# A change to a kernel

A Trainium2 kernel in raw Bass. Each change is traced through the code before it is run; then its result is given, and at the end why.

## The inputs

The reference program's inputs, by name, type and shape:

~~~text
x: float32 [1024, 512]
src: int32 [17408]
dst: int32 [17408]
L0_gnn_W: float32 [512, 512]
L0_gnn_b: float32 [512]
L0_gnn_diffusion_weights: float32 [4]
L0_ffn_Wg: float32 [512, 64]
L0_ffn_bg: float32 [64]
L0_ffn_W1: float32 [64, 512, 256]
L0_ffn_b1: float32 [64, 256]
L0_ffn_W2: float32 [64, 256, 512]
L0_ffn_b2: float32 [64, 512]
L0_ffn_gamma: float32 [512]
L0_ffn_beta: float32 [512]
L1_gnn_W1: float32 [512, 1024]
L1_gnn_att_src1: float32 [8, 128]
L1_gnn_att_dst1: float32 [8, 128]
L1_gnn_b1: float32 [1024]
L1_gnn_W2: float32 [1024, 512]
L1_gnn_att_src2: float32 [8, 64]
L1_gnn_att_dst2: float32 [8, 64]
L1_gnn_b2: float32 [512]
L1_ffn_Wr: float32 [512, 8]
L1_ffn_br: float32 [8]
L1_ffn_W1: float32 [8, 512, 256]
L1_ffn_b1: float32 [8, 256]
L1_ffn_W2: float32 [8, 256, 512]
L1_ffn_b2: float32 [8, 512]
~~~

## The kernel

This version passes the check below. Parts that the changes do not touch are left out, as marked.

~~~python
from contextlib import ExitStack
import concourse.bass as bass
from concourse import mybir
ALU = mybir.AluOpType
ACT = mybir.ActivationFunctionType
F32 = mybir.dt.float32
F32R = mybir.dt.float32r
BF16 = mybir.dt.bfloat16
F16 = mybir.dt.float16
I32 = mybir.dt.int32
U32 = mybir.dt.uint32
X = mybir.AxisListType.X
RMAX = bass.bass_isa.ReduceOp.max
P = 128
KIB = 1024
NEG = -1.0e30
LN_EPS = 1e-5
NEG_SLOPE = 0.2
def build(nc, ins, out):
    x_d, src_d, dst_d = ins["x"], ins["src"], ins["dst"]
    N, D = x_d.shape
    E = src_d.shape[0]
    NT = N // P
    KD = D // P
# ... lines 25 to 29 left out
    HEADS, CH1 = ins["L1_gnn_att_src1"].shape
# ... lines 31 to 35 left out
    EQ = E // EP
    assert E % EP == 0 and EQ <= P and N == 8 * P
    ctx = ExitStack()
    with ctx:
        used = []
        def sem(name):
            used.append(nc.alloc_semaphore(name))
            return used[-1]
# ... lines 44 to 49 left out
        def place(name, shape, dt, at):
            return nc.alloc_sbuf_tensor_at(name, shape, dt, offset=BASE + at)
# ... lines 52 to 54 left out
        PS = ctx.enter_context(nc.psum_tensor("PS", [P, 8, 512], F32))
        x = place("x_res", [P, NT, D], F32, 0)
        xln = place("xln", [P, NT, D], F32, 16 * KIB)
        xT = place("xT", [P, KD, N], F32, 32 * KIB)
# ... lines 59 to 61 left out
        ident = place("ident", [P, P], F32, 98 * KIB)
        onesb = place("onesb", [P, P], BF16, 98 * KIB + 512)
        before = place("before", [P, P], BF16, 98 * KIB + 768)
        zerob = place("zerob", [P, 512], BF16, 99 * KIB)
# ... lines 66 to 83 left out
        def bcast(v, n):
            return v.rearrange("(o n) -> o n", o=1).to_broadcast([P, n])
# ... lines 86 to 91 left out
        def layernorm(name, src, xln, xT, loaded=None):
# ... lines 93 to 99 left out
                    def link(ins):
                        n[0] += 1
                        ins.then_inc(s_chain, 1)
                        dve.wait_ge(s_chain, n[0])
# ... lines 104 to 159 left out
        rows = place("rows", [1, 6, NT], F32, 206 * KIB + 256)
# ... lines 161 to 177 left out
        with nc.Block() as block:
# ... lines 179 to 187 left out
            def _(pool):
                n = [0]
                def link(ins):
                    n[0] += 1
                    ins.then_inc(s_chp, 1)
                    pool.wait_ge(s_chp, n[0])
# ... lines 194 to 208 left out
                for t in range(NT):
                    own = slice(t * P, (t + 1) * P)
# ... lines 211 to 214 left out
            def _(dve):
                n = [0]
                def link(ins):
                    n[0] += 1
                    ins.then_inc(s_chain, 1)
                    dve.wait_ge(s_chain, n[0])
# ... lines 221 to 258 left out
                def scales():
# ... lines 260 to 265 left out
                    dve.scalar_tensor_tensor(nmr[:], mv[:, :, 0], -1.0, rs[:], ALU.mult, ALU.mult).then_inc(s_rs, 1)
# ... lines 267 to 271 left out
                for t in range(NT):
                    first = dve.value_load(rowi[0:1, 0, t:t + 1], min_val=0, max_val=NT * EQ)
# ... lines 274 to 292 left out
                for i in range(NT):
                    own = slice(i * P, (i + 1) * P)
# ... lines 295 to 304 left out
            def _(act):
                def turned_x(t):
                    act.wait_ge(s_xt, t + 1)
                    act.copy(by_tile(xT, t), PS[:, 4, :].rearrange("p (k n) -> p k n", k=KD)).then_inc(s_xtm, 1)
# ... lines 309 to 316 left out
                for t in range(NT):
                    act.activation(xln[:, t, :], x[:, t, :], ACT.Identity, bias=nmr[:, t:t + 1],
                                   scale=rs[:, t:t + 1]).then_inc(s_norm, 1)
                for t in range(NT):
# ... lines 321 to 323 left out
                    act.activation(mask[:, t, :], PS[:, 2 * (t % 2):2 * (t % 2) + 2, :].rearrange("p a n -> p (a n)"),
                                   ACT.Relu, bias=far[:], scale=NEG).then_inc(s_mask, 1)
# ... lines 326 to 332 left out
                    act.copy(hi_x[:, t, :], PS[:, 5, :]).then_inc(s_hi0, 1)
# ... lines 334 to 339 left out
            def _(pe):
# ... lines 341 to 375 left out
                for t in range(NT):
                    first = pe.value_load(rowi[0:1, 0, t:t + 1], min_val=0, max_val=NT * EQ)
# ... lines 378 to 409 left out
        s_sum, s_cur, s_hi, s_lo, s_acc = (sem("gnn_" + k) for k in ("sum", "cur", "hi", "lo", "acc"))
        s_chain = sem("gnn_chain")
        s_one, s_ln, s_none, s_log = (sem("gnn_" + k) for k in ("one", "ln", "none", "log"))
        with nc.Block() as block:
# ... lines 414 to 439 left out
            def _(act):
                for i in range(1, STEPS + 1):
                    for t in range(NT):
# ... lines 443 to 446 left out
                        act.activation(cur[:, n % 2, :], PS[:, n % 2, :], ACT.Copy,
                                       scale=rinv[:, t:t + 1]).then_inc(s_cur, 1)
# ... lines 449 to 453 left out
                        if i < STEPS:
                            act.copy(hi[(i + 1) % 2][:, t, :], cur[:, n % 2, :]).then_inc(s_hi, 1)
            @block.vector
            def _(dve):
                n_link = [0]
                def link(ins):
                    n_link[0] += 1
                    ins.then_inc(s_chain, 1)
                    dve.wait_ge(s_chain, n_link[0])
                def logs(s):
                    dve.wait_ge(s_ln, s + 1)
                    dve.wait_ge(s_none, s + 1)
                    dve.scalar_tensor_tensor(CT[:, s, :], least1[:, s % 2, :], 1 / (1 - NEG_SLOPE), CT[:, s, :],
                                             ALU.mult, ALU.add).then_inc(s_log, 1)
                for i in range(1, STEPS + 1):
                    for t in range(NT):
# ... lines 470 to 472 left out
                        if i == 1:
                            link(dve.tensor_scalar(acc[:, t, :], hi_x[:, t, :].bitcast(F32), wdiff[:, 0:1], None,
                                                   ALU.mult))
                            own = acc[:, t, :].rearrange("p (k n) -> p k n", k=KD)
# ... lines 477 to 484 left out
                        else:
                            dve.wait_ge(s_hi, n + 1)
                            dve.tensor_tensor(lo[(i + 1) % 2][:, t, :], cur[:, n % 2, :],
                                              hi[(i + 1) % 2][:, t, :].bitcast(F32), ALU.subtract).then_inc(s_lo, 1)
# ... lines 489 to 491 left out
        def routing(name, X0, K, logits_w, bias_d, b2_d, flat, NB, xs, xln, xT, sb, prefetch):
            s_w, s_log, s_logm, s_exp, s_pick = (sem(f"{name}_{k}") for k in ("w", "logits", "moved", "exp", "pick"))
            s_rank, s_pos, s_jt, s_sc, s_behind = (sem(f"{name}_{k}") for k in ("rank", "pos", "jtab", "scattered", "behind"))
            s_chain, s_lead, s_gate = sem(name + "_chain"), sem(name + "_lead"), sem(name + "_gate")
            s_sw = sem(name + "_sw")
            s_tw, s_twm, s_ready = sem(name + "_tw"), sem(name + "_twm"), sem(name + "_ready")
# ... lines 498 to 500 left out
            first, more, off, offo, nbi = sb["first"], sb["more"], sb["off"], sb["offo"], sb["nbi"]
            G, MG, pos, posi, offi = sb["G"], sb["MG"], sb["pos"], sb["posi"], sb["offi"]
            jtab, c0, c1, own, owni, start, starti = (
# ... lines 504 to 507 left out
            with nc.Block() as block:
                @block.sync
                def _(sp):
                    sp.dma_start(wg[:], logits_w.rearrange("(k p) n -> p k n", p=P)).then_inc(s_w, 16)
                    sp.dma_start(bg[:], bcast(bias_d, X0)).then_inc(s_w, 16)
                    sp.dma_start(b2s[:], b2_d).then_inc(s_w, 16)
# ... lines 514 to 526 left out
                def _(pe):
                    pe.wait_ge(s_w, 48)
# ... lines 529 to 542 left out
                    pe.matmul(PS[:, 4, 0:X0], onesb[:], zerob[:, 0:X0], start=True, stop=True).then_inc(s_rank, 1)
# ... lines 544 to 548 left out
                def _(act):
# ... lines 550 to 557 left out
                    act.copy(swT[:], PS[0:X0, 6:8, :].rearrange("p a n -> p (a n)")).then_inc(s_twm, 1)
                @block.vector
                def _(dve):
                    n = [0]
                    def link(ins):
                        n[0] += 1
                        ins.then_inc(s_chain, 1)
                        dve.wait_ge(s_chain, n[0])
                    dve.wait_ge(s_w, 48)
                    for t in range(NT):
# ... lines 568 to 574 left out
                        dve.tensor_scalar(nm[:, t:t + 1], nm[:, t:t + 1], -1.0, None, ALU.mult).then_inc(s_ready, 1)
# ... lines 576 to 641 left out
                    rows = cnt if flat else more
# ... lines 643 to 666 left out
        def router_buffers(tag, X0, K, NB, flat, at, scratch=None):
# ... lines 668 to 680 left out
            for group in (names, passing):
                if group is passing:
                    made["end"] = at
                    at = at if scratch is None else scratch
# ... lines 685 to 698 left out
        def load_weights(sp, W1_d, W2_d, one, j, s_w):
            sp.dma_start(w1r[:, j, :, :], W1_d[one].rearrange("o (k p) h -> p (o k) h", p=P)).then_inc(s_w[j], 16)
            sp.dma_start(w2r[:, j, :, :], W2_d[one].rearrange("o (k p) h -> p (o k) h", p=P)).then_inc(s_w[j], 16)
# ... lines 702 to 720 left out
        def wait(eng, s, v):
            if not isinstance(v, int) or v > 0:
                eng.wait_ge(s, v)
# ... lines 724 to 736 left out
        def attention_vectors(pool):
            s_wc, s_att, s_prod = [sem("v_w0"), sem("v_w1")], sem("v_att"), sem("v_prod")
            parts = [(ins[f"L1_gnn_W{n}"], ins[f"L1_gnn_att_src{n}"], ins[f"L1_gnn_att_dst{n}"], v, k, c)
# ... lines 740 to 746 left out
            for i, (W_d, src, dst, v, k, c) in enumerate(parts):
# ... lines 748 to 757 left out
                for a in range(2):
                    pool.tensor_tensor(prod[:], wc[:, i % 2, :], attc[:, a, :], ALU.mult).then_inc(s_prod, 1)
# ... lines 760 to 774 left out
        def experts(tag, blocks, table, W1_d, W2_d, b1_d, xs, ys, rows, loop, s_w, fetched, owner=None,
# ... lines 776 to 778 left out
            s_clear = sem(tag + "_clear")
# ... lines 780 to 789 left out
            s_xg = [sem(f"{tag}_xg{j}") for j in range(4)]
            s_ys = sem(tag + "_ys")
            s_t, s_tm, s_h, s_hm, s_y, s_ym = (sem(tag + "_" + k) for k in ("t", "tm", "h", "hm", "y", "ym"))
            s_hh, s_hl, s_wh, s_wl = (sem(f"{tag}_{k}") for k in ("hh", "hl", "wh", "wl"))
            s_b1, s_b1t, s_b1m = (sem(tag + "_" + k) for k in ("b1", "b1t", "b1m"))
# ... lines 795 to 798 left out
            with nc.Block() as block:
# ... lines 800 to 806 left out
                def _(sp):
                    sp.dma_start(b1s[0:NX, :], b1_d).then_inc(s_b1, 16)
                    def body(e, g, j, last):
                        wait(sp, s_y, e - 3)
# ... lines 811 to 817 left out
                def _(pe):
                    pe.wait_ge(s_b1, 16)
                    for c in range(HC):
                        mm = pe.transpose(PS[:, 6, c * NX:(c + 1) * NX], b1s[0:NX, c * P:(c + 1) * P],
                                          ident[0:NX, 0:NX])
                    mm.then_inc(s_b1t, 1)
                    def turn(e, g, j):
                        pe.wait_ge(s_xg[j], (g + 1) * (16 if counts is None else 32))
                        wait(pe, s_tm, e - 1)
                        for k in range(KD):
                            mm = pe.transpose(PS[:, j % 2, k * P:(k + 1) * P], xg[:, j, k * P:(k + 1) * P], ident[:])
                        mm.then_inc(s_t, 1)
                    def hidden(e, g, j):
                        pe.wait_ge(s_w[j], (g + 1) * 32)
                        pe.wait_ge(s_tm, e + 1)
                        wait(pe, s_hm, e - 1)
# ... lines 834 to 837 left out
                        mm.then_inc(s_h, 1)
                    def output(e, j):
                        pe.wait_ge(s_hl, e + 1)
                        pe.wait_ge(s_wl, e + 1)
                        wait(pe, s_ym, e - 1)
# ... lines 843 to 857 left out
                def _(act):
                    act.wait_ge(s_b1t, 1)
                    act.copy(b1T[:, :, 0:NX], PS[:, 6, 0:HC * NX].rearrange("p (c e) -> p c e", c=HC)).then_inc(s_b1m, 1)
                    act.wait_ge(s_b1m, 1)
                    def body(e, g, j, last):
                        col = expert(act, e)
                        act.wait_ge(s_h, e + 1)
                        wait(act, s_y, e - 1)
# ... lines 866 to 868 left out
                        a.then_inc(s_hm, 1)
                        act.wait_ge(s_hm, e + 1)
                        act.copy(hTh[:, j % 2, :, :], hT[:, j % 2, :, :]).then_inc(s_hh, 1)
# ... lines 872 to 875 left out
                    def upper(e, g, j):
                        act.wait_ge(s_w[j], (g + 1) * 32)
                        wait(act, s_y, e - 1)
                        act.copy(w2h[:, j % 2, :, :], w2r[:, j, :, :]).then_inc(s_wh, 1)
                    def store(e, j):
                        e = e if isinstance(e, int) else within(act.snap(e), 0, blocks - 1)
                        row = first_row(act, table, e, rows)
                        act.wait_ge(s_ym, e + 1)
                        wait(act, s_ys, 16 * (e + 1))
# ... lines 885 to 891 left out
                def _(dve):
                    def turned(e, j):
                        dve.wait_ge(s_t, e + 1)
                        wait(dve, s_h, e - 1)
                        dve.tensor_copy(xgT[:, j % 2, :, :].rearrange("p k n -> p (k n)"), PS[:, j % 2, :]
                                        ).then_inc(s_tm, 1)
                    def moved(e, g, j):
                        dve.wait_ge(s_y, e + 1)
                        wait(dve, s_ys, 16 * (e - 2))
                        dve.tensor_copy(yo[:, j, :], PS[:, 4 + j % 2, :]).then_inc(s_ym, 1)
                    def lower(e, g, j):
                        dve.wait_ge(s_wh, e + 1)
                        dve.tensor_tensor(w2l[:, j % 2, :, :], w2r[:, j, :, :], w2h[:, j % 2, :, :].bitcast(F32),
                                          ALU.subtract).then_inc(s_wl, 1)
                    turned(0, 0)
                    lower(0, 0, 0)
                    def body(e, g, j, last):
                        if not last:
                            turned(e + 1, (j + 1) % 4)
                        if not (isinstance(e, int) and e == 0):
                            moved(e - 1, g if j else g - 1, (j + 3) % 4)
                        dve.wait_ge(s_hh, e + 1)
                        dve.tensor_tensor(hTl[:, j % 2, :, :], hT[:, j % 2, :, :], hTh[:, j % 2, :, :].bitcast(F32),
                                          ALU.subtract).then_inc(s_hl, 1)
# ... lines 916 to 918 left out
                    moved(blocks - 1, (blocks - 1) // 4, (blocks - 1) % 4)
        phase()
        experts("x0", NX0, offi, ins["L0_ffn_W1"], ins["L0_ffn_W2"], ins["L0_ffn_b1"], xs_dram[0], ys_dram[0],
# ... lines 922 to 925 left out
        s_next, s_w, s_xg, s_ys = (sem("x1_" + k) for k in ("next", "w", "xg", "ys"))
        s_t, s_tm, s_h, s_hm, s_y, s_ym = (sem("x1_" + k) for k in ("t", "tm", "h", "hm", "y", "ym"))
        with nc.Block() as block:
            def each(eng, body):
                more = eng.value_load(owni[0:1, NO0:NO0 + 1], min_val=0, max_val=NO0)
                with eng.If(more > 0):
                    with eng.Fori(0, more) as j:
                        eng.wait_ge(s_next, j + 1)
                        body(j)
            @block.sync
            def _(sp):
                def body(j):
# ... lines 938 to 940 left out
                    sp.dma_start(w1r[:, 0, :, :], ins["L0_ffn_W1"][bass.ds(e, 1)].rearrange(
                        "o (k p) h -> p (o k) h", p=P)).then_inc(s_w, 16)
                    sp.dma_start(w2r[:, 0, :, :], ins["L0_ffn_W2"][bass.ds(e, 1)].rearrange(
                        "o (k p) h -> p (o k) h", p=P)).then_inc(s_w, 16)
# ... lines 945 to 951 left out
            def _(pe):
                def body(j):
                    pe.wait_ge(s_xg, (j + 1) * 16)
                    for k in range(KD):
                        mm = pe.transpose(PS[:, 0, k * P:(k + 1) * P], xg[:, 0, k * P:(k + 1) * P], ident[:])
                    mm.then_inc(s_t, 1)
                    pe.wait_ge(s_w, (j + 1) * 32)
# ... lines 959 to 963 left out
                    mm.then_inc(s_h, 1)
                    pe.wait_ge(s_hm, j + 1)
# ... lines 966 to 971 left out
            def _(act):
                def body(j):
                    e = act.value_load(owni[0:1, bass.ds(j, 1)], min_val=0, max_val=NX0 - 1)
                    act.wait_ge(s_h, j + 1)
# ... lines 976 to 978 left out
                    a.then_inc(s_hm, 1)
# ... lines 980 to 994 left out
        s_yb, s_gb = [sem(f"c0_yb{j}") for j in range(4)], sem("c0_gb")
        s_bias, s_sum, s_stat, s_sqrt, s_chain = (sem("c0_" + k) for k in ("bias", "sum", "stat", "sqrt", "chain"))
        s_scale, s_norm, s_beta, s_scaled = (sem("c0_" + k) for k in ("scale", "norm", "beta", "scaled"))
        with nc.Block() as block:
            @block.sync
            def _(sp):
                sp.dma_start(gamma[:], bcast(ins["L0_ffn_gamma"], D)).then_inc(s_gb, 16)
                sp.dma_start(beta[:], bcast(ins["L0_ffn_beta"], D)).then_inc(s_gb, 16)
# ... lines 1003 to 1021 left out
            def _(act):
# ... lines 1023 to 1025 left out
                for t in range(NT):
                    act.activation(o0[:, t, :], o0[:, t, :], ACT.Identity, bias=shift[:, t:t + 1],
                                   scale=rs[:, t:t + 1]).then_inc(s_norm, 1)
            @block.vector
            def _(dve):
                n = [0]
                def link(ins):
                    n[0] += 1
                    ins.then_inc(s_chain, 1)
                    dve.wait_ge(s_chain, n[0])
                top = r0["top"]
                for t in range(NT):
# ... lines 1038 to 1040 left out
                    link(dve.scalar_tensor_tensor(o0[:, t, :], yb[:, t % 4, 0, :], top[:, t, 0:1], o0[:, t, :],
                                                  ALU.mult, ALU.add))
                    dve.scalar_tensor_tensor(o0[:, t, :], yb[:, t % 4, 1, :], top[:, t, 1:2], o0[:, t, :],
                                             ALU.mult, ALU.add).then_inc(s_sum, 1)
# ... lines 1045 to 1051 left out
                link(dve.tensor_tensor(tq[:], tq[:], ve[:], ALU.mult))
                link(dve.tensor_tensor(tq[:], tq[:], sq[:], ALU.add))
                link(dve.tensor_scalar(tq[:], tq[:], 0.5, None, ALU.mult))
                link(dve.reciprocal(rs[:], tq[:]))
                dve.scalar_tensor_tensor(shift[:], mv[:, :, 0], -1.0, rs[:], ALU.mult, ALU.mult).then_inc(s_scale, 1)
                dve.wait_ge(s_gb, 32)
                dve.wait_ge(s_beta, NT)
                for t in range(NT + 1):
                    if t < NT:
                        dve.wait_ge(s_norm, t + 1)
                        dve.tensor_tensor(o0[:, t, :], o0[:, t, :], gamma[:], ALU.mult).then_inc(s_scaled, 1)
                    if t:
                        dve.wait_ge(s_scaled, t)
                        last = dve.tensor_tensor(x[:, t - 1, :], x[:, t - 1, :], o0[:, t - 1, :], ALU.add)
                link(last)
        x2T = place("x2T", [P, KF, N], F32, 16 * KIB)
        ab = place("ab", [P, NT, 2 * HEADS], F32, 96 * KIB + 768)
        as02 = place("as02", [P, NT, HEADS], F32, 97 * KIB + 256)
        b1T2 = place("b1T2", [P, HEADS], F32, 97 * KIB + 512)
        dn = place("dn", [P, 12], F32, 97 * KIB + 544)
        rd = place("rd", [P, 12], F32, 97 * KIB + 608)
# ... lines 1073 to 1082 stand in the diff
        adb = place("adb", [P, 2, N], F32, 185 * KIB)
        qb = place("qb", [P, 2, N], F32, 193 * KIB)
        o1 = place("o1", [P, 9, CH1], F32, 201 * KIB)
        def wide(first_bank):
            return PS[:, first_bank:first_bank + 2, :].rearrange("p a n -> p (a n)")
        def attend(tag, KI, CH, xT, W, W_d, v, h, bias_d, adr, qdr, final):
            F = HEADS * CH
            FH = F // 2
            PER = min(512 // (CH + 1), 4)
# ... lines 1092 to 1109 stand in the diff
            s_bias, s_relu, s_sum, s_all, s_exp, s_O, s_ev, s_tr, s_xm, s_chain = (
                sem(f"{tag}_{k}") for k in ("bias", "relu", "sum", "scores", "exp", "O", "ev", "tr", "xm", "chain"))
            s_oT, s_z, s_ze, s_ln = (sem(f"{tag}_{k}") for k in ("oT", "z", "ze", "ln"))
            with nc.Block() as block:
                @block.sync
                def _(sp):
                    for half in range(2):
                        sp.dma_start(W[half][:], W_d.rearrange(
                            "(k p) n -> p k n", p=P)[:, :, half * FH:(half + 1) * FH]).then_inc(s_w[half], 16)
                    if not final:
                        with nc.allow_non_contiguous_dma(reason="one value per head and partition"):
                            sp.dma_start(b1T2[:], bias_d.rearrange("(h c) -> c h", c=CH)).then_inc(s_bias, 16)
                    sp.wait_ge(s_am, 1)
                    sp.dma_start(adr, aTs[:]).then_inc(s_row, 16)
                    sp.wait_ge(s_row, 16)
# ... lines 1125 to 1157 stand in the diff
                    def exp(k):
                        hd, s = k // NT, k % NT
                        act.wait_ge(s_all, k + 1)
                        wait(act, s_O, k - PR + 1)
                        act.activation(PT[:, k % PR, :], am[:, k % RING, :], ACT.Exp, bias=as02[:, s, hd:hd + 1],
                                       scale=1 - NEG_SLOPE).then_inc(s_exp, 1)
                    def moved(hd):
                        act.wait_ge(s_O, NT * hd + NT)
                        wait(act, s_tr, hd)
                        act.copy(oT[:], PS[0:CH + 1, 0:2, :].rearrange("p a n -> p (a n)")).then_inc(s_oT, 1)
                    def out(hd, half):
# ... lines 1169 to 1194 stand in the diff
                        if not final and s == 1 and hd >= 2:
                            out(hd - 2, 1)
                    if not final:
                        out(HEADS - 2, 1)
                        out(HEADS - 1, 0)
                        out(HEADS - 1, 1)
                    else:
                        moved(HEADS - 1)
# ... lines 1203 to 1205 left out
                                           accum_out=sq[:, t:t + 1]).then_inc(s_ze, 1)
                            act.wait_ge(s_ze, t + 1)
                        act.activation(ve[:], sq[:], ACT.Ln).then_inc(s_ln, 1)
                @block.vector
                def _(dve):
                    def link(ins, n, s=s_chain):
                        ins.then_inc(s, 1)
                        dve.wait_ge(s, n)
# ... lines 1214 to 1231 stand in the diff
                        dve.tensor_tensor(am[:, k % RING, :], RELU, am[:, k % RING, :], ALU.add).then_inc(s_all, 1)
                    def normed(hd):
                        if final:
                            dve.wait_ge(s_tr, hd + 1)
                        else:
                            dve.wait_ge(s_O, NT * hd + NT)
                        bank = 2 if final else 0
                        O = PS[:, bank:bank + NBK, 0:PER * (CH + 1)].rearrange("p b (t c) -> p b t c", c=CH + 1)
                        link(dve.tensor_scalar(dn[:, 0:NBK * PER].rearrange("p (b t) -> p b t", t=PER), O[:, :, :, CH],
                                               1e-16, None, ALU.add), 2 * hd + 1)
                        link(dve.reciprocal(rd[:, 0:NBK * PER], dn[:, 0:NBK * PER]), 2 * hd + 2)
                        scale = rd[:, 0:NBK * PER].rearrange("p (b t) -> p b t", t=PER).unsqueeze(3).to_broadcast(
                            [P, NBK, PER, CH])
                        if final:
                            dst = zo[:, :, hd * CH:(hd + 1) * CH]
# ... lines 1247 to 1276 stand in the diff
                            n += 2
                            link(dve.tensor_tensor(zo[:, t, :], zo[:, t, :], bias[:], ALU.add), n - 1)
                            link(dve.tensor_reduce(dn[:, 0:1], zo[:, t, :], X, ALU.max), n)
                            dve.tensor_scalar(nmt[:, t:t + 1], dn[:, 0:1], -1.0, None, ALU.mult).then_inc(s_z, 1)
                            dve.wait_ge(s_z, t + 1)
                        dve.wait_ge(s_ln, 1)
                        link(dve.tensor_tensor(ve[:], ve[:], nmt[:], ALU.subtract), n + 1)
                        for t in range(NT):
                            last = dve.scalar_tensor_tensor(x[:, t, :], zo[:, t, :], ve[:, t:t + 1], x[:, t, :],
                                                            ALU.subtract, ALU.add)
                        link(last, n + 2)
                @block.tensor
                def _(pe):
                    for half in range(2):
                        for k in range(KI):
                            mm = pe.matmul(PS[0:2 * HEADS, 4 + half, :], v[:, k, :], xT[:, k, half * 512:(half + 1) * 512],
                                           start=(k == 0), stop=(k == KI - 1))
                    mm.then_inc(s_a, 1)
                    pe.wait_ge(s_am, 1)
                    for t in range(NT):
                        mm = pe.transpose(PS[:, 3, t * 2 * HEADS:(t + 1) * 2 * HEADS], aTs[:, t * P:(t + 1) * P],
                                          ident[0:2 * HEADS, 0:2 * HEADS])
# ... lines 1299 to 1328 stand in the diff
                                           PT[:, (NT * hd + s) % PR, half * 512:(half + 1) * 512], start=(s == 0),
                                           stop=(s == NT - 1))
                        mm.then_inc(s_O, 1)
# ... lines 1332 to 1384 stand in the diff
        W1t = [place(f"W1t{j}", [P, KD, F1 // 2], F32, at * KIB) for j, at in ((0, 16), (1, 177))]
        phase()
        attend("a1", KD, CH1, xT, W1t, ins["L1_gnn_W1"], v1, h1, ins["L1_gnn_b1"], a_dram[0], q_dram[0], False)
        h2 = place("h2", [P, NT, HEADS, CH2 + 1], F32, 112 * KIB)
        W2t = [place(f"W2t{j}", [P, KF, HEADS * CH2 // 2], F32, at * KIB) for j, at in ((0, 129), (1, 177))]
        phase()
        attend("a2", KF, CH2, x2T, W2t, ins["L1_gnn_W2"], v2, h2, ins["L1_gnn_b2"], a_dram[1], q_dram[1], True)
# ... lines 1392 to 1398 left out
        routing("rt1", NX1, 1, ins["L1_ffn_Wr"], ins["L1_ffn_br"], ins["L1_ffn_b2"], True, NB1,
                xs_dram[1], xln3, xT3, r1, lambda sp: None)
        def straight(eng, body):
# ... lines 1402 to 1404 left out
        experts("x2", NB1, r1["starti"], ins["L1_ffn_W1"], ins["L1_ffn_W2"], ins["L1_ffn_b1"], xs_dram[1],
# ... lines 1406 to 1408 left out
        s_zb, s_bias, s_sum, s_add, s_out = [sem(f"f_zb{t}") for t in range(NT)], sem("f_bias"), sem("f_sum"), sem("f_add"), sem("f_out")
        with nc.Block() as block:
# ... lines 1411 to 1427 left out
            def _(dve):
                for t in range(NT):
# ... lines 1430 to 1433 left out
                    dve.scalar_tensor_tensor(x[:, t, :], zb[:, t, :], r1["gate"][:, t:t + 1], x[:, t, :],
                                             ALU.mult, ALU.add).then_inc(s_add, 1)
_NAMES = ["x", "src", "dst", "L0_gnn_W", "L0_gnn_b", "L0_gnn_diffusion_weights", "L0_ffn_Wg", "L0_ffn_bg",
# ... lines 1437 to 1453 left out
~~~

## The check

Each version is built for the chip and then run in the instruction-level simulator with its race detector on. The run must end, and the outputs must be finite and agree with the reference within bounds. A version can fail by a data race, a semaphore race, a deadlock, NaN or inf, wrong values, a read of memory that it has not written, or a refusal by the build. The simulator fills memory that was never written with NaN and refuses most reads of bytes that still belong to an earlier tile.

## Change 1, to the kernel above

~~~diff
--- before.py
+++ after.py
@@ -1073,10 +1073,14 @@
         spare = place("spare", [P, HEADS], F32, 97 * KIB + 672)
         mrow = place("mrow", [P, 2, NT], F32, 97 * KIB + 704)
         zx = place("zx", [P, NT], F32, 97 * KIB + 768)
+        zy = place("zy", [P, NT], F32, 97 * KIB + 864)
         q4 = place("q4", [P, 2, NT], F32, 97 * KIB + 800)
         RING = 4
         PR = 4
         aTs = place("aTs", [2 * HEADS, N], F32, 102 * KIB)
+        a3 = place("a3", [P, N], BF16, 110 * KIB)
+        sel = place("sel", [P, 2 * HEADS], BF16, 97 * KIB + 832)
+        A3 = 64 + 2 * HEADS
         masked = place("masked", [P, N], F32, 106 * KIB)
         am = place("am", [P, RING, N], F32, 145 * KIB)
         PT = place("PT", [P, PR, N], F32, 161 * KIB)
@@ -1092,18 +1096,43 @@
             NBK = -(-NT // PER)
             SLOPE = 1 / NEG_SLOPE
             PAIRS = HEADS * NT
+            EVS = 1 if final else NBK
             RELU, ASB = wide(4), wide(6)
-            H_AFTER = {(0, 1): 0, (0, 3): 1, (0, 5): 2, (1, 1): 3, (1, 5): 4, (2, 1): 5, (2, 5): 6, (3, 1): 7}
-            H_MOVED = {(0, 4): 0, (0, 6): 1, (1, 0): 2, (1, 4): 3, (2, 0): 4, (2, 4): 5, (3, 0): 6, (3, 4): 7}
-            MAXED = {2: (0,), 3: (1,), 4: (2,), 5: (3,), 6: (4,), 7: (5, 6)}
+            H0 = 6
+            H_AFTER = dict(zip(((0, 1), (0, 3), (1, 1), (1, 5), (2, 1), (2, 5), (3, 5), (4, 1), (4, 5), (5, 1)),
+                               range(H0, 2 * NT)))
+            H_MOVED = {(hd + (s + 3) // NT, (s + 3) % NT): i for (hd, s), i in H_AFTER.items()}
+            def h_units(hd, s):
+                if hd < HEADS // 2:
+                    return s + 1
+                return NT + (hd - HEADS // 2) // 2 * (NT // 2) + s // 2 + 1
+            EARLY = 5
+            FIRST = {0: ((1, 5),), 1: ((1, 6),), 2: ((1, 7),), 3: ((2, 0), (2, 1)), 4: ((2, 2), (2, 3)),
+                     5: ((2, 4), (2, 5)), 6: ((2, 6), (2, 7)), 7: ((3, 0),)}
+            LATER = ({0: (1,), 1: (2,), 2: (3,), 3: (4,), 5: (5, 6), 6: (7,)} if final else
+                     {1: (1,), 2: (2,), 3: (3,), 4: (4, 5), 5: (6,), 6: (7,)})
+            def maxima(hd, s):
+                if hd == 0:
+                    return FIRST[s]
+                if s == NT - 1:
+                    return ((hd + 3, 0),) if hd + 3 < HEADS else ()
+                return tuple((hd + 2, t) for t in LATER.get(s, ())) if hd + 2 < HEADS else ()
+            A_ROW = {1: 2, **{8 * (hd - 3) + 5: hd for hd in range(3, HEADS)}}
+            Q_AFTER = {4: 1, 7: 2, **{NT * (hd - 1): hd for hd in range(3, HEADS)}}
             def h_before(hd, s):
-                return sum(at < (hd, s) for at in H_AFTER)
+                return H0 + sum(at < (hd, s) for at in H_AFTER)
             if final:
                 bias = place(tag + "_bias", [P, F], F32, 16 * KIB)
                 zo = place(tag + "_zo", [P, NT, F], F32, 129 * KIB)
                 zt = place(tag + "_zt", [P, 2, F], F32, 18 * KIB)
                 oT = place(tag + "_oT", [CH + 1, N], F32, 201 * KIB)
-            s_in, s_w = [sem(f"{tag}_rows{j}") for j in range(2)], [sem(f"{tag}_w{j}") for j in range(2)]
+            s_ad, s_qb = [sem(f"{tag}_ad{j}") for j in range(2)], [sem(f"{tag}_qb{j}") for j in range(2)]
+            s_w = [sem(f"{tag}_w{j}") for j in range(2)]
+            s_q0, s_q0m = sem(tag + "_q0"), sem(tag + "_q0_moved")
+            s_sel, s_high, s_rest, s_mid, s_last, s_a3 = (
+                sem(f"{tag}_{k}") for k in ("sel", "a_high", "a_rest", "a_mid", "a_last", "a_parts"))
+            rest = place(tag + "_rest", [2 * HEADS, N], F32, 157 * KIB)
+            mid = place(tag + "_mid", [2 * HEADS, N], BF16, 173 * KIB)
             s_a, s_am, s_row, s_b, s_bm, s_h, s_hm, s_ones, s_as, s_max, s_q, s_qc, s_qrow = (
                 sem(f"{tag}_{k}") for k in ("a", "am", "row", "b", "bm", "h", "hm", "ones", "as", "max", "q", "qc",
                                             "qrow"))
@@ -1125,33 +1154,62 @@
                     for hd in range(HEADS):
                         if hd >= 2:
                             sp.wait_ge(s_exp, NT * (hd - 1))
-                        sp.dma_start(adb[:, hd % 2, :], bcast(adr[HEADS + hd], N)).then_inc(s_in[hd % 2], 16)
-                        sp.wait_ge(s_q, hd + 1)
-                        with nc.allow_non_contiguous_dma(reason="one value per tile and partition"):
-                            sp.dma_start(qdr[hd].rearrange("(t p) -> p t", p=P), q4[:, hd % 2, :]).then_inc(s_qrow, 16)
-                        sp.wait_ge(s_qrow, 16 * (hd + 1))
-                        sp.dma_start(qb[:, hd % 2, :], bcast(qdr[hd], N)).then_inc(s_in[hd % 2], 16)
+                        sp.dma_start(adb[:, hd % 2, :], bcast(adr[HEADS + hd], N)).then_inc(s_ad[hd % 2], 16)
+                        if hd:
+                            sp.wait_ge(s_q, hd + 1)
+                            with nc.allow_non_contiguous_dma(reason="one value per tile and partition"):
+                                sp.dma_start(qdr[hd].rearrange("(t p) -> p t", p=P), q4[:, hd % 2, :]
+                                             ).then_inc(s_qrow, 16)
+                            sp.wait_ge(s_qrow, 16 * hd)
+                            sp.dma_start(qb[:, hd % 2, :], bcast(qdr[hd], N)).then_inc(s_qb[hd % 2], 16)
                         if final and hd == 4:
                             sp.wait_ge(s_hm, 2 * NT)
                             sp.dma_start(bias[:], bcast(bias_d, F)).then_inc(s_bias, 16)
-                def rows_in(eng, hd):
-                    eng.wait_ge(s_in[hd % 2], (hd // 2 + 1) * 32)
                 @block.gpsimd
                 def _(pool):
+                    def link(ins, n, s=s_qc):
+                        ins.then_inc(s, 1)
+                        pool.wait_ge(s, n)
+                    def q(hd):
+                        pool.wait_ge(s_max, NT * hd + NT)
+                        a_dst = ab[:, :, HEADS + hd:HEADS + hd + 1].rearrange("p t o -> p (t o)")
+                        link(pool.tensor_tensor(zx[:], mrow[:, hd % 2, :], a_dst, ALU.add), 4 * hd + 1)
+                        link(pool.tensor_scalar(zy[:], zx[:], 0.0, SLOPE - 1, ALU.max, ALU.mult), 4 * hd + 2)
+                        link(pool.tensor_tensor(zx[:], zx[:], zy[:], ALU.add), 4 * hd + 3)
+                        link(pool.tensor_tensor(zx[:], a_dst, zx[:], ALU.subtract), 4 * hd + 4)
+                        wait(pool, s_qrow, 16 * (hd - 2))
+                        pool.tensor_scalar(q4[:, hd % 2, :], zx[:], 1 / (SLOPE - 1), None, ALU.mult).then_inc(s_q, 1)
                     pool.memset(h[:, :, :, CH:CH + 1], 1.0).then_inc(s_ones, 1)
+                    pool.memset(a3[:], 0.0)
+                    pool.memset(sel[:], 0.0).then_inc(s_sel, 1)
+                    pool.wait_ge(s_sel, 1)
+                    for at in (0, 32, 64):
+                        own = slice(at, at + 2 * HEADS)
+                        pool.tensor_copy(sel[own, :], ident[own, own])
+                    pool.wait_ge(s_high, 1)
+                    pool.tensor_tensor(rest[:], aTs[:], a3[0:2 * HEADS, :], ALU.subtract).then_inc(s_rest, 1)
+                    pool.wait_ge(s_mid, 1)
+                    pool.tensor_tensor(rest[:], rest[:], mid[:], ALU.subtract).then_inc(s_last, 1)
+                    pool.wait_ge(s_bm, 1)
+                    q(0)
+                    pool.wait_ge(s_a3, 1)
                     for k in range(PAIRS):
                         hd, s = k // NT, k % NT
-                        if s == 0:
-                            rows_in(pool, hd)
+                        if k == 0:
+                            pool.wait_ge(s_q0m, 1)
+                        elif s == 0:
+                            pool.wait_ge(s_qb[hd % 2], 16 * (hd // 2 + hd % 2))
                         wait(pool, s_exp, k - RING + 1)
                         pool.tensor_tensor(am[:, k % RING, :], CT[:, s, :], qb[:, hd % 2, :], ALU.add
                                            ).then_inc(s_sum, 1)
+                        if k in Q_AFTER:
+                            q(Q_AFTER[k])
                 @block.scalar
                 def _(act):
                     def relu(k):
                         hd, s = k // NT, k % NT
                         if s == 0:
-                            rows_in(act, hd)
+                            act.wait_ge(s_ad[hd % 2], 16 * (hd // 2 + 1))
                         wait(act, s_all, k)
                         act.activation(RELU, adb[:, hd % 2, :], ACT.Relu, bias=ab[:, s, hd:hd + 1]
                                        ).then_inc(s_relu, 1)
@@ -1169,26 +1227,47 @@
                         act.wait_ge(s_tr, 2 * hd + half + 1)
                         act.activation(x2T[:, hd, half * 512:(half + 1) * 512], PS[:, 3, :], ACT.Relu,
                                        bias=b1T2[:, hd:hd + 1]).then_inc(s_xm, 1)
-                    def h_moved(half, t, bank):
-                        act.wait_ge(s_h, half * NT + t + 1)
-                        act.copy(h[:, t, half * HEADS // 2:(half + 1) * HEADS // 2, 0:CH],
-                                 PS[:, bank, 0:FH].rearrange("p (h c) -> p h c", c=CH)).then_inc(s_hm, 1)
+                    def h_moved(i, bank):
+                        act.wait_ge(s_h, i + 1)
+                        if i < NT:
+                            act.copy(h[:, i, 0:HEADS // 2, 0:CH],
+                                     PS[:, bank, 0:FH].rearrange("p (h c) -> p h c", c=CH)).then_inc(s_hm, 1)
+                            return
+                        quarter, t = (i - NT) // (NT // 2), (i - NT) % (NT // 2) * 2
+                        first = HEADS // 2 + 2 * quarter
+                        act.copy(h[:, t:t + 2, first:first + 2, 0:CH],
+                                 PS[:, bank, 0:FH].rearrange("p (t h c) -> p t h c", h=2, c=CH)).then_inc(s_hm, 1)
                     act.wait_ge(s_a, 1)
                     act.copy(aTs[:], PS[0:2 * HEADS, 4:6, :].rearrange("p a n -> p (a n)")).then_inc(s_am, 1)
-                    for t in range(NT):
-                        h_moved(0, t, t % 2)
+                    act.wait_ge(s_am, 1)
+                    act.wait_ge(s_sel, 1)
+                    act.copy(a3[0:2 * HEADS, :], aTs[:]).then_inc(s_high, 1)
+                    h_moved(0, 0)
+                    act.wait_ge(s_rest, 1)
+                    act.copy(mid[:], rest[:]).then_inc(s_mid, 1)
+                    h_moved(1, 1)
+                    act.wait_ge(s_mid, 1)
+                    act.copy(a3[32:32 + 2 * HEADS, :], mid[:])
+                    act.wait_ge(s_last, 1)
+                    act.copy(a3[64:64 + 2 * HEADS, :], rest[:]).then_inc(s_a3, 1)
+                    for i in range(2, H0 - 2):
+                        h_moved(i, i % 2)
+                    act.wait_ge(s_q0, 1)
+                    act.copy(qb[:, 0, :], PS[:, 2:4, :].rearrange("p a n -> p (a n)")).then_inc(s_q0m, 1)
                     if not final:
                         act.wait_ge(s_bias, 16)
                     act.wait_ge(s_bm, 2)
                     relu(0)
+                    for i in range(H0 - 2, H0):
+                        h_moved(i, i % 2)
                     for k in range(PAIRS):
                         hd, s = k // NT, k % NT
                         if k + 1 < PAIRS:
                             relu(k + 1)
                         exp(k)
                         if (hd, s) in H_MOVED:
-                            h_moved(1, H_MOVED[hd, s], 3)
-                        if final and s == 1 and hd:
+                            h_moved(H_MOVED[hd, s], 3)
+                        if final and s == 0 and hd:
                             moved(hd - 1)
                         if not final and s == 6 and hd:
                             out(hd - 1, 0)
@@ -1214,18 +1293,11 @@
                     def maxed(hd, t):
                         if t == 0:
                             dve.wait_ge(s_as, hd + 1)
+                            wait(dve, s_q, hd - 1)
                         wait(dve, s_max, NT * hd + t)
                         dve.memset(spare[:, t:t + 1], 0.0)
                         dve.tensor_tensor_reduce(masked[:], ASB, mask[:, t, :], 1.0, -3.0e38, ALU.subtract, ALU.max,
                                                  mrow[:, hd % 2, t:t + 1]).then_inc(s_max, 1)
-                    def q(hd):
-                        dve.wait_ge(s_max, NT * hd + NT)
-                        a_dst = ab[:, :, HEADS + hd:HEADS + hd + 1].rearrange("p t o -> p (t o)")
-                        link(dve.tensor_tensor(zx[:], mrow[:, hd % 2, :], a_dst, ALU.add), 3 * hd + 1, s_qc)
-                        link(dve.scalar_tensor_tensor(zx[:], zx[:], SLOPE, zx[:], ALU.mult, ALU.max), 3 * hd + 2, s_qc)
-                        link(dve.tensor_tensor(zx[:], a_dst, zx[:], ALU.subtract), 3 * hd + 3, s_qc)
-                        wait(dve, s_qrow, 16 * (hd - 1))
-                        dve.tensor_scalar(q4[:, hd % 2, :], zx[:], 1 / (SLOPE - 1), None, ALU.mult).then_inc(s_q, 1)
                     def counted(k):
                         dve.wait_ge(s_sum, k + 1)
                         dve.wait_ge(s_relu, k + 1)
@@ -1247,30 +1319,31 @@
                         else:
                             wait(dve, s_tr, 2 * hd)
                             dst = o1[:, 0:NBK * PER, :]
-                        dve.tensor_tensor(dst.rearrange("p (b t) c -> p b t c", t=PER), O[:, :, :, 0:CH], scale,
-                                          ALU.mult).then_inc(s_ev, 1)
+                        dst = dst.rearrange("p (b t) c -> p b t c", t=PER)
+                        if final:
+                            dve.tensor_tensor(dst, O[:, :, :, 0:CH], scale, ALU.mult).then_inc(s_ev, 1)
+                        else:
+                            for b in range(NBK):
+                                dve.tensor_tensor(dst[:, b, :, :], O[:, b, :, 0:CH], scale[:, b, :, :], ALU.mult
+                                                  ).then_inc(s_ev, 1)
                     dve.wait_ge(s_b, 1)
                     dve.tensor_copy(ab[:].rearrange("p t h -> p (t h)"), PS[:, 3, 0:NT * 2 * HEADS]).then_inc(s_bm, 1)
                     dve.wait_ge(s_bm, 1)
                     dve.tensor_scalar(as02[:], ab[:, :, 0:HEADS], NEG_SLOPE, None, ALU.mult).then_inc(s_bm, 1)
-                    for hd in range(2):
-                        for t in range(NT):
-                            maxed(hd, t)
-                        q(hd)
+                    for t in range(NT):
+                        maxed(0, t)
+                    for t in range(EARLY):
+                        maxed(1, t)
                     for k in range(PAIRS):
                         hd, s = k // NT, k % NT
                         counted(k)
-                        if s == 0 and hd and hd + 1 < HEADS:
-                            maxed(hd + 1, NT - 1)
-                            q(hd + 1)
-                        if hd and s == (4 if final else 1):
+                        if hd and s == (4 if final else 0):
                             normed(hd - 1)
-                        if hd + 2 < HEADS:
-                            for t in MAXED.get(s, ()):
-                                maxed(hd + 2, t)
+                        for ahead, t in maxima(hd, s):
+                            maxed(ahead, t)
                     normed(HEADS - 1)
                     if final:
-                        dve.wait_ge(s_ev, HEADS)
+                        dve.wait_ge(s_ev, HEADS * EVS)
                         dve.wait_ge(s_bias, 16)
                         n = 2 * HEADS
                         for t in range(NT):
@@ -1299,30 +1372,45 @@
                     mm.then_inc(s_b, 1)
                     def a_row(hd):
                         wait(pe, s_max, NT * hd)
+                        if hd >= 2:
+                            pe.wait_ge(s_a3, 1)
+                            for half in range(2):
+                                mm = pe.matmul(PS[:, 6 + half, :], sel[0:A3, hd:hd + 1].to_broadcast([A3, P]),
+                                               a3[0:A3, half * 512:(half + 1) * 512], start=True, stop=True)
+                            mm.then_inc(s_as, 1)
+                            return
                         for half in range(2):
                             mm = pe.matmul(PS[:, 6 + half, :], ident[0:2 * HEADS, hd:hd + 1].to_broadcast([2 * HEADS, P]),
                                            aTs[:, half * 512:(half + 1) * 512], start=True, stop=True)
                         mm.then_inc(s_as, 1)
-                    def h_tile(half, t, bank):
-                        for k in range(KI):
-                            mm = pe.matmul(PS[:, bank, 0:FH], xT[:, k, t * P:(t + 1) * P],
-                                           W[half][:, k, :], start=(k == 0), stop=(k == KI - 1))
+                    def h_tile(i, bank):
+                        FQ = FH // 2
+                        quarter, t = (i - NT) // (NT // 2), (i - NT) % (NT // 2) * 2
+                        parts = ([(i, 0, slice(0, FH), slice(0, FH))] if i < NT else
+                                 [(t + n, 1, slice(quarter * FQ, (quarter + 1) * FQ), slice(n * FQ, (n + 1) * FQ))
+                                  for n in range(2)])
+                        for tile, half, columns_in, columns_out in parts:
+                            for k in range(KI):
+                                mm = pe.matmul(PS[:, bank, columns_out], xT[:, k, tile * P:(tile + 1) * P],
+                                               W[half][:, k, columns_in], start=(k == 0), stop=(k == KI - 1))
                         mm.then_inc(s_h, 1)
+                    def h_ready(hd, s):
+                        pe.wait_ge(s_hm, h_units(hd, s))
                     def gather(hd, s):
-                        if s == 0:
-                            wait(pe, s_ev, hd)
-                            for b in range(NBK):
-                                pe.matmul(PS[:, b, 0:PER * (CH + 1)], onesb[:], zerob[:, 0:PER * (CH + 1)],
-                                          start=True, stop=False)
+                        h_ready(hd, s)
                         pe.wait_ge(s_exp, NT * hd + s + 1)
                         for d in range(NT):
+                            if s == 0 and d % PER == 0:
+                                wait(pe, s_ev, NBK * (hd - 1) + d // PER + 1)
                             mm = pe.matmul(PS[:, d // PER, (d % PER) * (CH + 1):(d % PER + 1) * (CH + 1)],
-                                           PT[:, (NT * hd + s) % PR, d * P:(d + 1) * P], h[:, s, hd, :], start=False,
+                                           PT[:, (NT * hd + s) % PR, d * P:(d + 1) * P], h[:, s, hd, :],
+                                           start=(s == 0 and d % PER == 0),
                                            stop=(s == NT - 1 and d in (NT - 1, *range(PER - 1, NT, PER))))
                         mm.then_inc(s_O, 1)
                     def columns(hd, s):
                         if s == 0:
                             wait(pe, s_oT, hd)
+                        h_ready(hd, s)
                         pe.wait_ge(s_exp, NT * hd + s + 1)
                         for half in range(2):
                             mm = pe.matmul(PS[0:CH + 1, half, :], h[:, s, hd, :],
@@ -1332,53 +1420,60 @@
                     def rows(hd, moved):
                         pe.wait_ge(s_oT, hd + 1)
                         wait(pe, s_ev, hd)
-                        wait(pe, s_hm, NT + moved)
+                        wait(pe, s_hm, moved)
                         for d in range(NT):
                             mm = pe.transpose(PS[:, 2 + d // PER, (d % PER) * (CH + 1):(d % PER + 1) * (CH + 1)],
                                               oT[:, d * P:(d + 1) * P], ident[0:CH + 1, 0:CH + 1])
                         mm.then_inc(s_tr, 1)
                     def turned(hd, half, moved):
-                        pe.wait_ge(s_ev, hd + 1)
+                        pe.wait_ge(s_ev, EVS * (hd + 1))
                         wait(pe, s_xm, 2 * hd + half)
-                        pe.wait_ge(s_hm, NT + moved)
+                        pe.wait_ge(s_hm, moved)
                         for d in range(NT // 2):
                             mm = pe.transpose(PS[:, 3, d * P:(d + 1) * P], o1[:, half * NT // 2 + d, :], ident[:])
                         mm.then_inc(s_tr, 1)
+                    def q_row(hd):
+                        pe.wait_ge(s_q, hd + 1)
+                        pe.wait_ge(s_bm, 1)
+                        for t in range(NT):
+                            mm = pe.matmul(PS[:, 2 + t // 4, (t % 4) * P:(t % 4 + 1) * P],
+                                           q4[:, hd % 2, t:t + 1].to_broadcast([P, P]), ident[:], start=True, stop=True)
+                        mm.then_inc(s_q0, 1)
                     a_row(0)
                     pe.wait_ge(s_w[0], 16)
-                    for t in range(NT):
-                        wait(pe, s_hm, t - 1)
-                        h_tile(0, t, t % 2)
-                        if t == 4:
+                    for i in range(H0):
+                        wait(pe, s_hm, i - 1)
+                        h_tile(i, i % 2)
+                        if i == H0 - 3:
                             a_row(1)
+                            q_row(0)
                     pe.wait_ge(s_w[1], 16)
-                    pe.wait_ge(s_hm, NT)
+                    pe.wait_ge(s_hm, H0)
+                    pe.wait_ge(s_q0m, 1)
                     pe.wait_ge(s_ones, 1)
-                    pe.wait_ge(s_bm, 1)
                     turns = 0
                     for k in range(PAIRS):
                         hd, s = k // NT, k % NT
-                        if s == 0 and hd + 2 < HEADS:
-                            a_row(hd + 2)
+                        if k in A_ROW:
+                            a_row(A_ROW[k])
                         columns(hd, s) if final else gather(hd, s)
                         if (hd, s) in H_AFTER:
-                            t = H_AFTER[hd, s]
-                            wait(pe, s_hm, NT + t)
+                            wait(pe, s_hm, H_AFTER[hd, s])
                             if final:
                                 wait(pe, s_ev, hd if s > 2 else hd - 1)
                             else:
                                 wait(pe, s_xm, turns)
-                            h_tile(1, t, 3)
+                            h_tile(H_AFTER[hd, s], 3)
                         if final and s == 2 and hd:
                             rows(hd - 1, h_before(hd, s))
                         if not final and s in (3, 7) and hd:
                             turned(hd - 1, s // 7, h_before(hd, s))
                             turns += 1
                     if final:
-                        rows(HEADS - 1, NT)
+                        rows(HEADS - 1, 2 * NT)
                     else:
-                        turned(HEADS - 1, 0, NT)
-                        turned(HEADS - 1, 1, NT)
+                        turned(HEADS - 1, 0, 2 * NT)
+                        turned(HEADS - 1, 1, 2 * NT)
         phase()
         layernorm("ln2", x, xln, xT)
         h1 = place("h1", [P, NT, HEADS, CH1 + 1], F32, 112 * KIB)
~~~

### Trace

1. Hunks in order.
- Placement: `zy`, `a3` and `sel` are added, with `A3 = 64 + 2 * HEADS`.
- Schedule: `H_AFTER` and `H_MOVED` are rewritten; `FIRST`, `LATER`, `A_ROW` and `Q_AFTER` are new. Semaphores `s_ad`, `s_qb`, `s_q0`, `s_q0m`, `s_sel`, `s_high` to `s_a3` are added, with buffers `rest` and `mid`.
- sync: head 0 no longer takes its `qb` row through DRAM.
- gpsimd: `q(hd)` moves here, along with the split of `aTs` into bf16 parts in `a3`.
- scalar: the `a3` copies, the `qb` slot 0 copy from PSUM banks 2 and 3, and `h_moved` by unit.
- vector: `maxed` order, and `normed` per bank.
- tensor: `a_row` from `sel` and `a3`, `h_tile` by unit, `gather` without the zeroing matmul, and `q_row`.

2. HEADS from the map. `ab` runs from 96 KiB+768 to `as02` at 97 KiB+256, which is 512 bytes = NT(8) × 2·HEADS × 4, so HEADS = 8. Offsets from 97 KiB:
- `spare` 672–704, `mrow` 704–768, `zx` 768–800.
- `q4 [P, 2, NT]` F32 is 64 bytes, at 800–864. Slot 0 is 800–832 and slot 1 is 832–864.
- `sel [P, 16]` BF16 is 32 bytes at `97 * KIB + 832`, so 832–864.
- `zy` 864–896.
`sel` therefore lies exactly on `q4[:, 1, :]`. Are the two lifetimes disjoint? Step 3 follows this.

3. Writers of slot 1: `pool.tensor_scalar(q4[:, hd % 2, :], ...)` for hd = 1, 3, 5, 7. `Q_AFTER = {4: 1, 7: 2, ...}` puts q(1) after Pool's sum of pair 4. Readers of `sel`: `a_row(hd)` for hd >= 2, and `A_ROW = {1: 2, 5: 3, 13: 4, ...}`. So `sel` is live to a_row(7) at pair 37, well past q(1).

Order of q(1) against a_row(2):
- a_row(2) waits for `s_max` 16 (`wait(pe, s_max, NT * hd)`) and `s_a3`.
- q(1) waits for `s_max` NT·1+NT = 16, then its own `s_qc` links; `wait(pool, s_qrow, -16)` is no wait. Before it, pair 4's sum waits for `s_exp` 1.
- `s_exp` 1 comes from exp(0), which needs nothing of a_row(2). `s_as` 3 is awaited only by `maxed(2, 0)` on Vector, after counted(3).
- Does q(1) wait on anything after a_row(2)? Pool's earlier sums need only `s_q0m` and exp(0). PE's read of `sel` and Pool's write to the same bytes are both released by `s_max` 16, with nothing between. They are unordered.

4. The later `sel` reads. a_row(3) waits for `s_max` 24. `FIRST[6]` gives (2,6) and (2,7) after counted(6), which waits for `s_sum` 7, and Pool's sum of pair 6 comes after q(1). So a_row(3) always reads `sel` after q(1) overwrote it: column 3 is then the upper half of `q4[:, 1, 1]`, not a unit selector. Rows of heads 3 onwards are corrupted on every schedule. How far that moves the outputs depends on the softmax shift, since q is a per-destination offset. An extreme offset could overflow or underflow.

5. Other placements.
- `a3` takes 110–112 KiB, between `masked` (106–110) and h at 112.
- `rest` at 157–161 overlies `am` slot 3 (145+12). Its last read carries `s_a3`, and Pool runs `pool.wait_ge(s_a3, 1)` before its first `am` write.
- `mid` at 173–175 overlies `PT` slot 3. exp(3) waits for `s_all`, which depends on Pool after `s_a3`. Both close.

6. Set-up of `sel` and `a3`. The partition starts 0, 32 and 64 are quadrant starts. The copies into `sel` precede `s_last`, `s_a3` follows `s_last`, and PE waits for `s_a3`. The first fill is ordered; `a3` rows 16–31 and 48–63 are zeroed by the memset. Operands `sel` and `a3` are both bf16, K = 80.

7. `q_row(0)`: out[m, n] = `q4[n, t]`, into banks 2 and 3. Bank 3 was read by Vector's `ab` copy, and `pe.wait_ge(s_bm, 1)` covers it. The Scalar copy gives `s_q0m`, which PE awaits before the pair loop. It reads slot 0 only, clear of `sel`.

8. `gather` without the zeroing. CH1 is taken as 128 from `W1t` and `x2T` sizes, so PER = 3 and NBK = 3. The ninth slot of bank 2 is no longer written by `gather`, yet `normed` reads `O[:, :, :, CH]` over nine. Is it NaN? `q_row` filled all 512 columns of bank 2, so finite values stand there, and the ninth slot of `o1` is not used by `turned` (d to 7). Starting on d % PER == 0 clears the bank's bits, by the Trainium skill's PSUM page; later d then overwrite. The waits `NBK * (hd - 1) + d // PER + 1` match three `s_ev` increments per head. This closes.

9. Deadlock samples.
- First: PE at i = 3 waits for `s_max` 8 and `s_q` 1; Vector needs `s_as` 1, and Pool needs `s_bm` and its own part of the split, which needs unit 0. It advances.
- Middle: turned(0,1) at (1,7) waits for `s_hm` 10. Unit 9 moves at (2,0) after exp(16), which needs `s_O` 13; PE has reached 16. `maxed(5, 0)` after counted(23) waits for `s_q` 4 from q(4) after pair 24, whose sum needs `s_exp` 21. It advances.
- Last: units 8–15 end at (5,1), before heads 6 and 7 need them, and before out(4, 0) overwrites `xT` at 32 KiB. No cycle appears.

10. `s_qb` counts. Head 1 needs 16 on slot 1, head 2 needs 16 on slot 0, and head 3 needs 32 on slot 1; the DMA increments agree. `q` waits for `s_qrow` 16·(hd-2), which matches one DMA less since head 0 sends none. `maxed` of head hd+2 waits for `s_q` hd+1 before reusing `mrow`. These close.

11. Weighing. The shared bytes of `sel` and `q4[:, 1, :]` are the fault. Its first encounter is a_row(2) on PE against q(1) on Pool, with no ordering in either direction, in the first `attend`. The corrupted selectors of heads 3 onwards come later. The forecast is a data race.

Verdict before the run: it fails with a data race (chance of passing: 3 in 100).

### Result

The version failed with a data race.

~~~text
RaceCondition: Single-core race (core 0)
WRITE(q4_6466) without proper synchronization with prior op READ(sel_6469) which is PE instruction #2261, but this WRITE is only synchronized with PE instructions through #2251.
Prior Instruction I-7845 :  PE Matmult out=[dt.float32@PS_set+3584:[[4096, 128], [1, 512]]] in=[dt.bfloat16@a3_6468_set+512:[[1024, 80], [1, 512]], dt.bfloat16@sel_6469_set+2:[[16, 80], [0, 128]]] start_tensor_calc=True stop_tensor_calc=True tile_size=(128, 128) tile_position=(0, 0)  update:S[a1_as]++1
Current Instruction I-6696 :  PL TensorScalarPtr wait:S[a1_qc]>=8 out=[dt.float32@q4_6466_set+8:[[16, 128], [1, 8]]] in=[dt.float32@zx_6464_set:[[8, 128], [1, 8]], 0.25] op0=AluOpType.mult reverse0=False op1=AluOpType.bypass reverse1=False apply_transpose=False is_tensor_scalar_addr=False is_scalar_tensor_tensor=False is_tensor_tensor_scan=False negate_second_output=False  update:S[a1_q]++1
~~~

## Trying a fix

Steps 2 and 3 found it: `sel_6469_set+2` is PE's a_row(2) read in #2261, `q4_6466_set+8` is Pool's q(1) write, synchronized only through #2251. `sel` needs its own bytes; 896 to 928 follow `zy`. Separately, Sync's `hd == 4` wait would deadlock the second `attend`.

~~~diff
--- before.py
+++ after.py
@@ -1080,5 +1080,5 @@
         aTs = place("aTs", [2 * HEADS, N], F32, 102 * KIB)
         a3 = place("a3", [P, N], BF16, 110 * KIB)
-        sel = place("sel", [P, 2 * HEADS], BF16, 97 * KIB + 832)
+        sel = place("sel", [P, 2 * HEADS], BF16, 97 * KIB + 896)
         A3 = 64 + 2 * HEADS
         masked = place("masked", [P, N], F32, 106 * KIB)
@@ -1163,5 +1163,5 @@
                             sp.wait_ge(s_qrow, 16 * hd)
                             sp.dma_start(qb[:, hd % 2, :], bcast(qdr[hd], N)).then_inc(s_qb[hd % 2], 16)
-                        if final and hd == 4:
+                        if final and hd == 6:
                             sp.wait_ge(s_hm, 2 * NT)
                             sp.dma_start(bias[:], bcast(bias_d, F)).then_inc(s_bias, 16)
~~~

At 896 `sel` touches neither `q4` nor `zy` and ends before `ident`; a left-out placement there is the main risk. With `hd == 4`, Sync awaits `s_hm` 16, given after exp(44), while relu(40) awaits head 5's `adb` from Sync. At `hd == 6` the rows of heads 5 and 6 are already issued, and head 7's row waits for `s_exp` 48 anyway. A pass is likely, short of a hidden third fault. Chance of passing: 87 in 100.

The patched version passed the check.

The run confirms that both edits together remove the race and let the check finish, in the simulator and not on a chip. The patch cures the overlap; the bytes at 896 were free as far as the printed lines show, a guess at the left-out ones. The hunk `hd == 6` was not tested alone. It gives up the earlier `bias` load. By the code, `hd == 5` would also come after head 5's rows.

## Why change 1 failed

The rule comes from the Trainium skill's architecture page: engines run independently and only semaphores order them. Before the change no other printed buffer lay on the bytes of `q4`, so no order between PE and Pool was needed there.

A chip would be harmed: even if a_row(2) won, a_row(3) would read q values as selectors.

By the code, a second rule also applies: an in-order queue must not wait for a count whose producer needs that queue's later work. Before, the last unit moved at (3, 4), ahead of head 5.

The trace in hindsight. The forecast was right. Steps 2 and 3 decided it.

Step 9 is false twice. "`s_q` 4 from q(4) after pair 24, whose sum needs `s_exp` 21": the fourth increment is q(3), after pair 16, whose sum needs `s_exp` 13.

"No cycle appears" misses the final `attend`, where the unchanged wait at `if final and hd == 4` closes one, since unit 15 now moves only at (5, 4). The failing run stopped at the race first, and the patched version moved the wait, so no run showed this deadlock; it rests on the code.

The results leave step 4's corrupted values untested.

To carry over. When a change places a buffer by hand, compare its byte range with every neighbour's full extent, all slots included. Where two ranges overlap, the uses of a value of one in the shared bytes must end before the other writes there, and that order must be enforced. When it delays the last producer of a count, recheck every unchanged wait for that count.
